# A change to a kernel

A Trainium2 kernel in raw Bass. Each change is traced through the code before it is run; then its result is given, and at the end why.

## The inputs

The reference program's inputs, by name, type and shape:

~~~text
x: float32 [1250, 1024]
src: int32 [41250]
dst: int32 [41250]
edge_weight: float32 [41250]
L0_gnn_bias: float32 [1024]
L0_mix_W_qkv: float32 [1024, 3072]
L0_mix_qn_w: float32 [1024]
L0_mix_kn_w: float32 [1024]
L0_mix_W_out: float32 [1024, 1024]
L0_mix_b_out: float32 [1024]
L0_ffn_norm_scale: float32 [1024]
L0_ffn_gate_w: float32 [1024, 8]
L0_ffn_gate_b: float32 [8]
L0_ffn_mlp1_w: float32 [8, 1024, 512]
L0_ffn_mlp1_b: float32 [8, 512]
L0_ffn_mlp2_w: float32 [8, 256, 1024]
L0_ffn_mlp2_b: float32 [8, 1024]
~~~

## The kernel

This version passes the check below. Parts that the changes do not touch are left out, as marked.

~~~python
from contextlib import ExitStack
import concourse.bass as bass
from concourse import mybir
F32 = mybir.dt.float32
F16 = mybir.dt.float16
I32 = mybir.dt.int32
U32 = mybir.dt.uint32
ALU = mybir.AluOpType
ACT = mybir.ActivationFunctionType
AX = mybir.AxisListType
ENG = mybir.EngineType
P = 128
N, D = 1250, 1024
TT = 125
NT = N // TT
KT = D // P
# ... lines 17 to 20 left out
BIAS = 2 * HID + D
# ... lines 22 to 25 left out
WINDOWS = D // WIN
# ... lines 27 to 35 left out
PIECE = 2048
# ... lines 37 to 44 left out
SX = 32.0
# ... lines 46 to 52 left out
A_AT = 40000
B_AT = A_AT + 65536
C_AT = B_AT + 32768
S_AT = C_AT + 32768
TOP = 212800
def build_gps_layer(nc, x, edges, gnn_bias, w_qkv, qn_w, kn_w, w_flat, b_out,
# ... lines 59 to 63 left out
    with ExitStack() as ctx:
        arena = ctx.enter_context(nc.sbuf_tensor("arena", [P, TOP // 4], F32))
# ... lines 66 to 68 left out
        sem = lambda name: ctx.enter_context(nc.semaphore(name))
        def view(at, shape, dt=F32):
            size = 2 if dt == F16 else 4
            n = 1
            for s in shape:
                n *= s
            assert at % 4 == 0 and at + n * size <= TOP, (at, shape)
            v = arena[:, at // 4:at // 4 + -(-n * size // 4)]
            if dt != F32:
                v = v.bitcast(dt)
            v = v[:, 0:n]
            if len(shape) == 2:
                v = v.rearrange("p (a b) -> p a b", a=shape[0])
            if len(shape) == 3:
                v = v.rearrange("p (a b c) -> p a b c", a=shape[0], b=shape[1])
            return v
        class Place:
            def __init__(self, at, end):
                self.at, self.end = at, end
            def __call__(self, shape, dt=F32):
# ... lines 89 to 91 left out
                v = view(self.at, shape, dt)
                self.at += -(-n // 32) * 32
                assert self.at <= self.end, (self.at, self.end)
                return v
        S = Place(S_AT, TOP)
        ident = S([P])
        ones = S([P])
        upper = S([P])
        zeros = S([P], F16)
        col_iota = S([P, 2], F16)
# ... lines 102 to 108 stand in the diff
        one_hot_at = S.at
# ... lines 110 to 115 stand in the diff
        wkv = view(A_AT, [2, KT, 2048], F16)
        ut = view(A_AT, [KT, N])
        ut16 = view(A_AT, [KT, 2 * NT // 2, AW], F16)
# ... lines 119 to 122 left out
        after_q = tail.at
        wq = [wq_first, tail([2, KT, P], F16)]
        acc_lo_part = [tail([8 * P], F16) for _ in range(6)]
        tail.at = after_q + 4 * KT * P
# ... lines 127 to 130 left out
        w_acc = view(C_AT, [WINDOWS * P])
        C = Place(C_AT, S_AT)
        edges_all = view(C_AT, [9 * P + 6], I32)
        src_i = C([3, P], I32); dst_i = C([3, P], I32)
        ew = C([3, P]); prev_i = C([3, 2], I32)
        assert C.at == C_AT + 9 * P * 4 + 32
# ... lines 137 to 142 left out
        step_iota = C([STEPS])
        win_pick = C([3, STEPS])
        win_f = C([STEPS])
# ... lines 146 to 152 stand in the diff
        vt_ = [B([PAIRS, 130], F16) for _ in range(2)]
        junk = B([512], F16)
        xs = [B([D]) for _ in range(2)] + xs_late
        B.at = B_AT + 2 * PIECE * 4
        acc_lo_part += [B([8 * P], F16) for _ in range(2)]
        wo = view(B_AT, [2, KT, D], F16)
        acc_hi_part = view(table_at, [WINDOWS // 8, 8 * P], F16)
        T = Place(table_at, TOP)
        xm = [T([D]) for _ in range(2)]
        tm = [T([D]) for _ in range(2)]
        xn2 = T([D])
# ... lines 164 to 167 left out
        after_quarter = T.at
        bias_b = T([D]); scale_b = T([D])
# ... lines 170 to 178 left out
        C = Place(C_AT, S_AT)
        bias = C([3 * BIAS])
# ... lines 181 to 185 left out
        rows = [T2([D]) for _ in range(2)]
        row_idx = [T2([1], I32) for _ in range(2)]
        rowT = [T2([2, KT, P], F16) for _ in range(2)]
        ysb = [T2([D]) for _ in range(2)]
# ... lines 190 to 200 left out
        place_hot = R([2 * NT, P], F16); block_token = R([2 * NT, BLOCKS], F16); block_hot = R([2 * NT, BLOCKS])
        R2 = Place(A_AT, A_AT + 40000)
        block_p = R2([2, 2 * NT, BLOCKS], F16); p_hl = R2([2, 2 * NT], F16)
# ... lines 204 to 212 stand in the diff
        part_out = [sem(f"part_out{h}") for h in range(2)]
        table_mm = sem("table_mm"); table_step = sem("table_step"); table_read = sem("table_read"); table_done = sem("table_done")
        knw_in = sem("knw_in"); qn_in = sem("qn_in"); qn_ready = sem("qn_ready"); acc_zero = sem("acc_zero")
        t_whole = sem("t_whole");
        kv_mm = sem("kv_mm"); k_sq = sem("k_sq"); kw_ready = sem("kw_ready"); k_hi = sem("k_hi")
        k_ss = sem("k_ss"); k_sd = sem("k_sd"); k_rs = sem("k_rs"); v_hi = sem("v_hi")
        v_lo = sem("v_lo"); kv_used = sem("kv_used")
        hot_ready = sem("hot_ready"); hot_key = sem("hot_key"); step_mm = sem("step_mm"); acc_done = sem("acc_done")
        dve_step = sem("dve_step"); act_step = sem("act_step"); pool_step = sem("pool_step")
        kv_zero = sem("kv_zero"); kvn_ready = sem("kvn_ready"); kvt_psum = sem("kvt_psum"); kvt_hi = sem("kvt_hi"); kvt_ready = sem("kvt_ready")
        qk_ready = sem("qk_ready"); q_sq = sem("q_sq"); m_mm = sem("m_mm"); m_hi = sem("m_hi"); m_done = sem("m_done")
# ... lines 224 to 253 left out
        START = 1
# ... lines 255 to 257 left out
            def done(self, ins):
                self.n += 1
                ins.then_inc(self.s, 1)
                self.eng.wait_ge(self.s, self.base + self.n)
# ... lines 262 to 275 left out
        kv_rows = w_qkv.rearrange("(k p) c -> p k c", p=P)
        def wkv_part(l, m):
# ... lines 278 to 285 stand in the diff
            return list(range(a, a + HALVES_OF[i]))
        def half_rows(ref, n):
# ... lines 288 to 290 left out
        Q_AT = {}
        for u in range(11):
            if u in (1, 3, 5, 7, 9, 10):
                Q_AT[u, "mid"] = KV_GROUPS + len(Q_AT)
            Q_AT[u, "end"] = KV_GROUPS + len(Q_AT)
        assert len(Q_AT) == Q_GROUPS
# ... lines 297 to 319 left out
        def _(sp):
            def load_x(i):
                if i >= 4:
                    sp.wait_ge(xt_psum, 2 * (i - 3))
# ... lines 324 to 332 stand in the diff
            load_wkv(2)
# ... lines 334 to 347 stand in the diff
                    sp.wait_ge(wkv_lo, 8)
                else:
# ... lines 350 to 357 left out
            def load_wq(t, h):
                if t > 0:
                    sp.wait_ge(q_mm, 6 * t + 3 * h - 3)
                for hl in range(2):
                    sp.dma_start(wq[h][:, hl].rearrange("p k c -> p (k c)"), split_dram[hl, t, :, h * D:(h + 1) * D]).then_inc(wq_in[h], 16)
            def load_wo(hl):
                for m in range(N_PIECE_O):
                    sp.dma_start(wo[:, hl, 2 * m:2 * m + 2, :], split_dram[hl, N_PIECE_Q + m].rearrange("p (k c) -> p k c", c=D)).then_inc(wo_in[hl], 16)
            def load_wg():
                for half in range(2):
                    for hl in range(2):
                        sp.dma_start(wg[:, hl, :, half * 512:half * 512 + 512],
                                     wg_dram[hl].rearrange("(k p c) -> p k c", p=P, c=D)[:, :, half * 512:half * 512 + 512]).then_inc(wg_in[half], 16)
            for i in range(NT):
                for n in halves(i):
                    if n == 2 * EARLY - 1:
                        sp.wait_ge(kv_mm, 4 * NT)
# ... lines 375 to 386 left out
            sp.wait_ge(kv_used, START + NT)
# ... lines 388 to 450 left out
            def load_bias(e, s):
                at = e % 3 * BIAS
                sp.dma_start(bias[:, at:at + 2 * HID], mlp1_b[e * 2 * HID:(e + 1) * 2 * HID].partition_broadcast(P)).then_inc(s, 16)
                sp.dma_start(bias[:, at + 2 * HID:at + BIAS], mlp2_b[e * D:(e + 1) * D].partition_broadcast(P)).then_inc(s, 16)
# ... lines 455 to 467 left out
            sp.wait_ge(gate_done, START + NT)
# ... lines 469 to 475 left out
            for e in range(3, E):
                done = sp.value_load(base_i[0:1, e - 2:e - 1], min_val=1, max_val=BLOCKS)
                sp.wait_ge(y_ready, START + done)
# ... lines 479 to 484 left out
        def _(pool):
            st = Steps(pool, pool_step)
            for s in (at_done,):
                pool.sem_inc(s, START)
# ... lines 489 to 499 left out
            pool.memset(zeros, 0.0).then_inc(consts, 1)
# ... lines 501 to 504 left out
            pool.wait_ge(kv_mm, 4 * NT)
            pool.memset(kvn, 0.0).then_inc(kv_zero, 1)
            pool.wait_ge(kv_used, START + NT)
# ... lines 508 to 512 left out
            def attend_lo(j, g, unit):
                pool.wait_ge(at_hi, unit + 1)
                pool.tensor_tensor(ut16[:, j, bass.ds(2 * g + 1, 1), :].rearrange("p o n -> p (o n)"), att[j % 2],
                                   ut16[:, j, bass.ds(2 * g, 1), :].rearrange("p o n -> p (o n)"), ALU.subtract).then_inc(at_done, 1)
# ... lines 517 to 519 left out
            pool.tensor_tensor(bias_b, bias_b, tm[1], ALU.add).then_inc(mixc_ready, 1)
            pool.wait_ge(mixc_ready, 1)
            def mix_in(i, h, t):
                pool.wait_ge(xm_in[h], 32 * (t + 1))
                pool.tensor_tensor(xm[h][0:TT], xm[h][0:TT], bias_b[0:TT], ALU.add).then_inc(xb_ready, 1)
            def mix_out(i, h):
                pool.wait_ge(t_ready, i + 1)
                pool.tensor_tensor(xm[h][0:TT], xm[h][0:TT], xn2[0:TT], ALU.add).then_inc(base_ready, 1)
# ... lines 528 to 554 left out
            for e in range(E - 1):
                for c, at in enumerate(([o // 2 for o in slot_off], [0, BIAS, 2 * BIAS])):
                    pool.memset(moves[:, c, e:e + 1], float(at[(e + 1) % 3] - at[e % 3])).then_inc(route_iota, 1)
# ... lines 558 to 565 left out
            def add_block(b, s):
# ... lines 567 to 572 left out
                pool.indirect_dma_start(out=out, out_offset=bass.IndirectOffsetOnAxis(ap=to_idx[s], axis=0), in_=ysb[s], in_offset=None,
                                        compute_op=ALU.add).then_inc(y_added, 16)
# ... lines 575 to 591 left out
        def _(pe):
            for s in (kv_used, gate_mm):
                pe.sem_inc(s, START)
            pe.wait_ge(consts, 11)
            rows_of = [P, P, LAST_ROWS]
            def first_counts():
                pe.wait_ge(table_step, 1)
                for r in range(3):
                    for q in range(r):
                        pe.matmul(bank[7][:, r:r + 1], ones[0:rows_of[q], :], n_win[0:rows_of[q], q:q + 1], start=(q == 0), stop=False)
                    mm = pe.matmul(bank[7][:, r:r + 1], upper[0:rows_of[r], :], n_win[0:rows_of[r], r:r + 1], start=(r == 0), stop=True)
                mm.then_inc(table_mm, 1)
# ... lines 604 to 609 left out
            def xt_half(i, half):
                o = bank[xt_bank(i, half)]
                for k in range(4):
                    mm = pe.transpose(o[:, k * TT:(k + 1) * TT], xs[i % 4][0:TT, (4 * half + k) * P:(4 * half + k + 1) * P], ident[0:TT, 0:TT])
                mm.then_inc(xt_psum, 1)
            def kv_unit(i, b, c0):
                for k in range(KT):
                    for n, (l, r) in enumerate(((0, 0), (0, 1), (1, 0))):
                        mm = pe.matmul(bank[b][0:TT, :], xt[:, l, k, tok(i)], wkv[:, r, k, c0:c0 + 512],
                                       start=(k == 0 and n == 0), stop=(k == KT - 1 and n == 2))
                mm.then_inc(kv_mm, 1)
            def kv_sums():
                for p in range(PAIRS):
                    for l, r in ((0, 0), (0, 1), (1, 0)):
                        mm = pe.matmul(bank[3 + p // 3][:, (p % 3) * 130:(p % 3) * 130 + 129], kt_[l][0:TT, p * P:(p + 1) * P],
                                       vt_[r][0:TT, p, 0:129], start=False, stop=False, skip_group_check=True)
                mm.then_inc(kv_used, 1)
# ... lines 627 to 631 left out
            def steps(n, zero_with, slot=None):
# ... lines 633 to 636 left out
                pe.wait_ge(acc_done, START + n)
                for half in range(2):
                    pe.matmul(bank[6 + half], zeros, zero_with, start=True, stop=False, skip_group_check=True)
                for j in range(G):
                    lo, key_hi, key_lo = (one_hot[h][:, m, :].rearrange("p (a k j) -> p a k j", a=G // 2, j=2)[:, j // 2, :, j % 2] for m in range(3))
                    o = windows[:, bass.ds(slot[j], P)]
# ... lines 643 to 660 stand in the diff
            pe.wait_ge(wkv_lo, 8)
            pe.wait_ge(kw_ready, 2)
            kv_unit(0, 1, 1536)
            any_kv = wkv[:, 0, 0, 0:512]
            pe.wait_ge(xt_done, 4)
            kv_unit(1, 0, 0)
            for b in range(3):
# ... lines 668 to 686 stand in the diff
            for i in range(2, NT):
                n = 4 * (i - 2)
                pe.wait_ge(xt_done, 2 * i + 2)
                kv_unit(i, 0, 0)
                slot = step_slots(n)
                pe.wait_ge(v_lo, 2 * i)
                kv_sums()
                steps(n, any_kv, slot)
# ... lines 695 to 701 stand in the diff
                steps(n + 2, any_kv)
                if i + 1 < NT:
                    pe.wait_ge(xt_done, 2 * i + 3)
                    xt_half(i + 1, 1)
                pe.wait_ge(kw_ready, 2 * i + 2)
                kv_unit(i, 1, 1536)
# ... lines 708 to 724 left out
            def sums_of_squares(g):
                pe.wait_ge(q_split, START + 3 * (KT - 1) + g + 1)
                pe.matmul(bank[SQUARES[g]][:, 0:GRP[g][1]], ones, qss[:, g, 0:GRP[g][1]], start=True, stop=True).then_inc(eps_mm, 1)
            def attend_unit(j, g, unit, early=False):
                if early:
                    pe.wait_ge(eps_ready, 1)
                if unit >= 2:
                    pe.wait_ge(at_f, START + unit - 1)
                pe.matmul(bank[unit_bank(unit)][:, 0:AW], head_mask, ut[:, j, g * AW:(g + 1) * AW], start=True, stop=True).then_inc(at_mm, 1)
            any_x = xt[:, 0, 0, 0:512]
            def q_units(t, first=False, last=False):
                for u in range(6):
# ... lines 737 to 740 left out
                    pe.wait_ge(q_evac, START + 6 * t + (max(u - 2, 0) if isinstance(t, int) and t == 0 else u - 2))
# ... lines 742 to 781 left out
            pe.wait_ge(acc_done, START + GROUPS)
            pe.wait_ge(wg_in[0], 32)
            pe.wait_ge(q_evac, START + 3 * KT)
# ... lines 785 to 791 left out
            pe.wait_ge(at_f, START + 4)
# ... lines 793 to 798 left out
            pe.wait_ge(at_done, START + PAIRS)
# ... lines 800 to 802 left out
            def mix_tile(i, h, t, attend=True):
# ... lines 804 to 808 left out
                if h == 0:
                    pe.wait_ge(at_done, START + PAIRS * (t + 1))
# ... lines 811 to 822 left out
            def gate_logits(i):
                pe.wait_ge(tt_done, 2 * (i + 1))
                pe.wait_ge(gate_done, START + i)
# ... lines 826 to 869 left out
            def down(b):
                off = pe.value_load(blk_i[0:1, bass.ds(b, 1)], min_val=0, max_val=TOP // 2 - 12288)
                pe.wait_ge(a_done, b + 1)
                pe.wait_ge(y_ready, START + b)
# ... lines 874 to 902 left out
        def _(act_e):
            a_ = act_e
            st = Steps(a_, act_step)
            for s in (q_evac,):
                a_.sem_inc(s, START)
            a_.wait_ge(consts, 11)
            a_.activation(tiny[:, 7:8], eps_x, ACT.Sqrt)
# ... lines 910 to 920 stand in the diff
                    a_.wait_ge(wkv_lo, 8)
                a_.wait_ge(stage_in[n % 2], 16 * (n // 2 + 1))
# ... lines 923 to 932 stand in the diff
                a_.activation(vt_[0][0:TT, 4 * c:4 * c + 4, 0:P], bank[2 - c][0:TT, :].rearrange("p (a b) -> p a b", b=P),
                              ACT.Copy, scale=tiny[0:TT, 4:5]).then_inc(v_hi, 1)
# ... lines 935 to 1004 stand in the diff
                    a_.activation(kvt[:, 0, 4 * b * P:4 * (b + 1) * P], bank[3 + b][:, :], ACT.Copy).then_inc(kvt_hi, 1)
            def fold_hi(n):
                k, half = divmod(n, 2)
                a_.wait_ge(m_mm, n + 1)
                a_.activation(wo[:, 0, k, half * 512:half * 512 + 512], bank[fold_bank(n)][:, :], ACT.Copy, scale=FOLD).then_inc(m_hi, 1)
            a_.wait_ge(qk_ready, 1)
            def acc_part_hi(k):
                a_.activation(acc_hi_part[:, k, :], w_acc[:, k * D:(k + 1) * D], ACT.Copy).then_inc(acc_hi, 1)
            def eps_part(g):
# ... lines 1014 to 1016 left out
                a_.activation(eps_row[:, GRP[g][0]:sum(GRP[g])], bank[SQUARES[g]][:, 0:GRP[g][1]], ACT.Sqrt, bias=eps_den, scale=64e-12 / D).then_inc(eps_ready, 1)
            def attend_hi(j, g, unit):
                a_.wait_ge(at_f, START + unit + 1)
                a_.activation(ut16[:, j, 2 * g, :], att[j % 2], ACT.Copy).then_inc(at_hi, 1)
            def q_turn(t, first=False, last=False):
                for u in range(6):
# ... lines 1023 to 1027 left out
                    a_.wait_ge(q_split, START + max(6 * t + u - 1, 0))
                    a_.activation(usq[u % 2][:, 0:n], bank[u % 3][:, 0:n], ACT.Square, scale=1.0 / (SX * SW)).then_inc(q_sq, 1)
                    a_.activation(ut[:, 2 * t + h, a:a + n], bank[u % 3][:, 0:n], ACT.Relu, scale=ks_sum[:, 2 * t + h:2 * t + h + 1]).then_inc(q_evac, 1)
# ... lines 1031 to 1039 left out
                    for k in splits(6 * t + u):
                        if k == 0:
                            a_.wait_ge(acc_done, START + GROUPS)
# ... lines 1043 to 1049 left out
            def mix_sqrt(i, h):
                a_.wait_ge(stat2_ready, 2 * i + 1)
                a_.activation(ln_sd[0:TT, h, :], ln_mv[0:TT, h, 1:2], ACT.Sqrt, bias=eps_b[0:TT]).then_inc(sd2_ready, 1)
                a_.wait_ge(stat2_ready, 2 * i + 2)
                a_.activation(tiny[0:TT, 1:2], tiny[0:TT, 0:1], ACT.Sqrt, bias=eps_t[0:TT], scale=1.0 / (ST * ST)).then_inc(sd2_ready, 1)
            def tt_copy(i):
                a_.wait_ge(tt_psum, i + 1)
                a_.wait_ge(gate_mm, START + i)
                for b in range(2):
                    a_.activation(tt[:, 4 * b:4 * b + 4, :], bank[4 + b][:, 0:4 * TT].rearrange("p (k n) -> p k n", n=TT), ACT.Copy).then_inc(tt_done, 1)
            def quarter_split(q):
# ... lines 1061 to 1063 left out
                a_.activation(quarter_part[q % 2][:, 0, :], quarter[q % 2], ACT.Copy, scale=SW).then_inc(quarter_hi, 1)
# ... lines 1065 to 1092 left out
            def row_hi(b, s, first=False):
# ... lines 1094 to 1096 left out
                for q in range(2):
                    a_.activation(rowT[s][:, 0, 4 * q:4 * q + 4, :], bank[2 + 2 * s + q][:, :].rearrange("p (k n) -> p k n", n=P), ACT.Copy).then_inc(rt_hi, 1)
            def act_hi(b):
                a_.wait_ge(at_psum, b + 1)
                a_.wait_ge(y_mm, b)
                a_.activation(actT[:, 0, :, :], bank[7][:, 0:2 * P].rearrange("p (k n) -> p k n", n=P), ACT.Copy).then_inc(a_hi, 1)
            def sigmoid(b):
                a_.wait_ge(glu_ready, b + 1)
                a_.wait_ge(act_ready, b)
                a_.activation(sg, glu, ACT.Sigmoid, scale=1.702).then_inc(sg_ready, 1)
            def scale_y(b, s):
                a_.wait_ge(y_ready, START + b + 1)
                a_.activation(ysb[s], ysb[s], ACT.Copy, scale=p_of[:, bass.ds(b, 1)]).then_inc(y_scaled, 1)
# ... lines 1110 to 1129 left out
        def _(v):
            st = Steps(v, dve_step)
            for s in (at_f, gate_done, y_ready, acc_done, q_split):
                v.sem_inc(s, START)
            v.wait_ge(consts, 11)
            flat = lambda a: a.rearrange("p a b -> p (a b)")
            def window_counts():
                v.wait_ge(table_in, 16)
                st.done(v.tensor_scalar(flat(hi_i), flat(src_i), 7, None, ALU.logical_shift_right))
                st.done(v.tensor_copy(flat(hi_f), flat(hi_i)))
                st.done(v.tensor_scalar(flat(hi_i), flat(src_i), P - 1, None, ALU.bitwise_and))
                v.tensor_copy(flat(lo_c), flat(hi_i))
                v.tensor_scalar(flat(big), flat(hi_f), float(D // P), 16384.0, ALU.is_ge, ALU.mult)
                st.done(v.tensor_copy(flat(key_c), flat(dst_i)))
                st.done(v.scalar_tensor_tensor(flat(key_c), flat(key_c), float(D // P), flat(hi_f), ALU.mult, ALU.add))
                st.done(v.tensor_tensor(flat(key_c), flat(key_c), flat(big), ALU.add))
                for c, col in ((0, 0), (1, P - 1)):
                    ins = v.tensor_scalar(ends_i[:, :, c], dst_i[:, :, col], 4, None, ALU.logical_shift_right)
                st.done(ins)
                st.done(v.tensor_scalar(prev_w, prev_i[:, :, 1], 4, None, ALU.logical_shift_right))
                st.done(v.tensor_scalar(w_prev, prev_w, float(WINDOWS - 1), 1.0, ALU.min, ALU.add))
                st.done(v.tensor_scalar(w_first, ends_i[:, :, 0], float(WINDOWS - 1), None, ALU.min))
                st.done(v.tensor_tensor(w_first, w_first, w_prev, ALU.min))
                st.done(v.tensor_scalar(w_last, ends_i[:, :, 1], float(WINDOWS - 1), None, ALU.min))
                v.scalar_tensor_tensor(n_win, w_last, 1.0, w_first, ALU.add, ALU.subtract).then_inc(table_step, 1)
            def window_picks():
# ... lines 1156 to 1159 left out
                for r in range(3):
                    st.done(v.tensor_scalar(pick[:, r, :], step_iota, first[:, r:r + 1], None, ALU.is_ge))
                    st.done(v.scalar_tensor_tensor(pick[:, r, :], step_iota, past[:, r:r + 1], pick[:, r, :], ALU.is_lt, ALU.mult))
                    ins = v.scalar_tensor_tensor(win_pick[:, r, :], step_iota, shift[:, r:r + 1], pick[:, r, :], ALU.add, ALU.mult)
# ... lines 1164 to 1168 left out
            def read_keys():
# ... lines 1170 to 1172 left out
                v.tensor_tensor(wlo, wsc, whi16, ALU.subtract)
                st.done(v.tensor_scalar(base_f, by_group(win_f)[:, :, 0], float(WINDOWS - G), None, ALU.min))
                v.tensor_scalar(base_at, base_f, float(P), None, ALU.mult)
                st.done(v.tensor_tensor(by_group(slot_f0), by_group(win_f), base_f.unsqueeze(2).to_broadcast([P, GROUPS + 2, G]), ALU.subtract))
                v.tensor_scalar(slot_at, slot_f0, 0.0, float(P), ALU.max, ALU.mult)
                v.wait_ge(table_mm, 5)
# ... lines 1179 to 1196 stand in the diff
                                xt[:, 0, 4 * half:4 * half + 4, tok(i)], ALU.subtract).then_inc(xt_done, 1)
            def wkv_part_lo(m):
                v.wait_ge(wkv_hi, m + 1)
                v.scalar_tensor_tensor(wkv_part(1, m), wide_part(m), SW, wkv_part(0, m), ALU.mult, ALU.subtract).then_inc(wkv_lo, 1)
            pairs_of = lambda a: a.rearrange("p (a k j) -> p a k j", a=G // 2, j=2)
            columns = col_iota.unsqueeze(1).to_broadcast([P, G // 2, P, 2])
            def make(n):
                s = n % 2
                cols = lambda a: a[:, n * G:(n + 1) * G].rearrange("p (a j) -> p a j", j=2).unsqueeze(2).to_broadcast([P, G // 2, P, 2])
                key_hot = pairs_of(one_hot[s][:, 1, :])
                v.tensor_tensor(key_hot, columns, cols(key16), ALU.is_equal).then_inc(hot_key, 1)
                v.tensor_tensor(pairs_of(one_hot[s][:, 0, :]), columns, cols(lo16), ALU.is_equal)
                v.wait_ge(hot_key, 2 * n + 1)
                v.tensor_tensor(pairs_of(one_hot[s][:, 2, :]), key_hot, cols(wlo), ALU.mult).then_inc(hot_key, 1)
                v.wait_ge(hot_key, 2 * n + 2)
                v.tensor_tensor(key_hot, key_hot, cols(whi16), ALU.mult).then_inc(hot_ready, 1)
            def accumulate(n):
                s = n % 2
                _, at = nc.values_load_multi_w_load_instructions(
                    base_at[0:1, bass.ds(n, 1)], engines=(ENG.DVE,), min_val=0, max_val=(WINDOWS - G) * P,
                    skip_runtime_bounds_check_because="the table clips the first window of a group to WINDOWS - G")
# ... lines 1218 to 1319 stand in the diff
                v.wait_ge(kv_used, START + NT)
                for b in range(3):
# ... lines 1322 to 1325 left out
                st.done(v.reciprocal(ks_inv, ks_sum))
# ... lines 1327 to 1329 left out
                for b in range(3):
                    n = min(3, PAIRS - 3 * b)
                    for r0 in (0, 64):
                        ins = v.tensor_tensor(kvn[r0:r0 + 64, 3 * b:3 * b + n, r0:r0 + 64],
                                              bank[3 + b][r0:r0 + 64, 0:390].rearrange("p (a b) -> p a b", b=130)[:, 0:n, r0:r0 + 64],
                                              ks_inv[r0:r0 + 64, 3 * b:3 * b + n].unsqueeze(2).to_broadcast([64, n, 64]), ALU.mult)
# ... lines 1336 to 1342 left out
            def fold_lo(n):
# ... lines 1344 to 1346 left out
                v.scalar_tensor_tensor(wo[:, 1, k, c], bank[fold_bank(n)][:, :], FOLD, wo[:, 0, k, c], ALU.mult, ALU.subtract).then_inc(m_done, 1)
            def acc_part_lo(k):
                v.wait_ge(acc_hi, k + 1)
                v.tensor_tensor(acc_lo_part[k], w_acc[:, k * D:(k + 1) * D], acc_hi_part[:, k, :], ALU.subtract).then_inc(acc_lo, 1)
            def q_unit(t, u):
# ... lines 1352 to 1354 left out
                v.wait_ge(q_split, START + 6 * t + u)
                v.tensor_tensor(qss[:, g, 0:n], qss[:, g, 0:n], usq[u % 2][:, 0:n], ALU.add).then_inc(q_split, 1)
            def attend_unit(j, g, unit):
# ... lines 1358 to 1362 left out
                if unit >= 2:
                    v.wait_ge(at_done, START + unit - 1)
                st.done(v.tensor_tensor(a, o[:, 0:AW], eps_row[:, cols], ALU.add))
                st.done(v.reciprocal(a, a))
                v.scalar_tensor_tensor(a, ut[:, j, cols], SQ, a, ALU.mult, ALU.mult).then_inc(at_f, 1)
            def q_turn(t, first=False, last=False):
# ... lines 1369 to 1375 stand in the diff
                    if first and u == 3:
                        kvt_lo()
# ... lines 1378 to 1392 left out
            def add_half(i, h, half):
# ... lines 1394 to 1397 left out
                v.scalar_tensor_tensor(xm[h][0:TT, c], o[0:TT, :], 1.0 / (SX * SW), xm[h][0:TT, c], ALU.mult, ALU.add).then_inc(x1_half, 1)
            def mix_norm(i, t, h):
# ... lines 1400 to 1403 left out
                v.bn_aggr(ln_mv[0:TT, h, :], ln_st[0:TT, h, :]).then_inc(stat2_ready, 1)
                v.wait_ge(sd2_ready, 2 * i + 1)
                st.done(v.reciprocal(ln_rs[0:TT, h, :], ln_sd[0:TT, h, :]))
                v.tensor_scalar(tiny[0:TT, 0:1], ln_mv[0:TT, h, 1:2], ln_rs[0:TT, h, :], ln_rs[0:TT, h, :], ALU.mult, ALU.mult).then_inc(stat2_ready, 1)
                v.wait_ge(base_ready, i)
                v.tensor_scalar(xn2[0:TT], xm[h][0:TT], ln_mv[0:TT, h, 0:1], ln_rs[0:TT, h, :], ALU.subtract, ALU.mult).then_inc(xn2_ready, 1)
# ... lines 1410 to 1413 left out
                v.scalar_tensor_tensor(tm[h][0:TT], xn2[0:TT], tiny[0:TT, 2:3], scale_b[0:TT], ALU.mult, ALU.mult).then_inc(t_ready, 1)
            def gate(i):
                v.wait_ge(gate_mm, START + i + 1)
                v.scalar_tensor_tensor(logits[0:TT, bass.ds(i, 1), :].rearrange("p a b -> p (a b)"), bank[6][0:TT, 0:E], 1.0 / ST, gate_bias[0:TT],
                                       ALU.mult, ALU.add).then_inc(gate_done, 1)
            def quarter_split(q):
                v.wait_ge(quarter_hi, q + 1)
                v.scalar_tensor_tensor(quarter_part[q % 2][:, 1, :], quarter[q % 2], SW, quarter_part[q % 2][:, 0, :], ALU.mult, ALU.subtract).then_inc(quarter_lo, 1)
# ... lines 1422 to 1466 left out
            v.wait_ge(gate_done, START + NT)
# ... lines 1468 to 1474 left out
            v.tensor_tensor(pe_[0:TT], top_v[0:TT, :, 1], top_v[0:TT, :, 0], ALU.subtract).then_inc(route_exp, 1)
# ... lines 1476 to 1479 left out
            v.tensor_tensor(flat(both[0:TT]), flat(oh[0][0:TT]), flat(oh[1][0:TT]), ALU.add).then_inc(route_mm, 1)
# ... lines 1481 to 1523 left out
            v.tensor_scalar(tok_of, bank[4][:, 0:BLOCKS], -1.0, 0.0, ALU.add, ALU.max).then_inc(tokens_ready, 1)
# ... lines 1525 to 1545 left out
            def swiglu(b):
                at = v.value_load(bias_i[0:1, bass.ds(b, 1)], min_val=0, max_val=2 * BIAS)
# ... lines 1548 to 1560 left out
            def evac_y(b, s):
                at = v.value_load(bias_i[0:1, bass.ds(b, 1)], min_val=0, max_val=2 * BIAS)
# ... lines 1563 to 1630 left out
~~~

## The check

Each version is built for the chip and then run in the instruction-level simulator with its race detector on. The run must end, and the outputs must be finite and agree with the reference within bounds. A version can fail by a data race, a semaphore race, a deadlock, NaN or inf, wrong values, a read of memory that it has not written, or a refusal by the build. The simulator fills memory that was never written with NaN and refuses most reads of bytes that still belong to an earlier tile.

## Change 1, to the kernel above

~~~diff
--- before.py
+++ after.py
@@ -102,7 +102,7 @@
         eps_x = S([1]); eps_k = S([1]); eps_den = S([1]); eps_b = S([1]); eps_t = S([1])
         qnw = S([KT])
         ks_sum = S([PAIRS]); ks_inv = S([PAIRS])
-        ln_st = S([2, 12]); ln_mv = S([2, 2]); ln_sd = S([2, 1]); ln_rs = S([2, 1]); tiny = S([8])
+        ln_st = S([2, 12]); ln_mv = S([2, 2]); ln_sd = S([2, 1]); ln_rs = S([2, 1]); tiny = S([8]); row_st = S([2, 8])
         table_at = S.at
         key16 = S([STEPS], F16); lo16 = S([STEPS], F16); whi16 = S([STEPS], F16); wlo = S([STEPS], F16)
         slot_at = S([STEPS], I32); base_at = S([GROUPS + 2], I32)
@@ -110,6 +110,7 @@
         one_hot = [S([3, G * P], F16) for _ in range(2)]
         stage_at = S.at
         stage = [S([HALF]) for _ in range(2)]
+        xs_late_at = S.at
         xs_late = [S([D]) for _ in range(2)]
         wq_first = S([2, KT, P], F16)
         xt = view(XNT_AT, [2, KT, N], F16)
@@ -146,7 +147,7 @@
         wsc = C([STEPS])
         B = Place(B_AT, C_AT)
         part = [B([2, HALF], F16) for _ in range(2)]
-        wide = [view(one_hot_at, [PIECE]), view(stage_at, [PIECE]), view(B_AT, [PIECE])]
+        wide = [view(one_hot_at, [PIECE]), view(stage_at, [PIECE]), view(B_AT, [PIECE]), view(xs_late_at, [PIECE])]
         knw = B([D])
         kw = B([512])
         kt_ = [B([D], F16) for _ in range(2)]
@@ -204,9 +205,9 @@
         prob = R([2, NT]); pe_ = R([NT]); pden = R([NT]); idx_f = R([NT, E])
         passed = sem("passed"); table_in = sem("table_in"); consts = sem("consts")
         x_in = [sem(f"x_in{b}") for b in range(4)]
-        xn_ready = sem("xn_ready"); stat_ready = sem("stat_ready"); sd_ready = sem("sd_ready")
+        xn_first = sem("xn_first"); xn_ready = sem("xn_ready"); row_sum = sem("row_sum"); row_mean = sem("row_mean"); row_sq = sem("row_sq"); row_var = sem("row_var"); row_sd = sem("row_sd"); row_rs = sem("row_rs"); stat_ready = sem("stat_ready"); sd_ready = sem("sd_ready")
         xt_psum = sem("xt_psum"); xt_hi = sem("xt_hi"); xt_done = sem("xt_done")
-        wide_in = [sem(f"wide_in{b}") for b in range(3)]
+        wide_in = [sem(f"wide_in{b}") for b in range(4)]
         wkv_hi = sem("wkv_hi"); wkv_lo = sem("wkv_lo")
         stage_in = [sem(f"stage_in{h}") for h in range(2)]
         part_hi = sem("part_hi"); piece_done = sem("piece_done")
@@ -278,8 +279,8 @@
             q, below = divmod(m, 2)
             return wkv[:, l, 4 * below:4 * below + 4, q * 512:(q + 1) * 512]
         def wide_part(m):
-            return wide[m % 3].rearrange("p (k c) -> p k c", k=4)
-        HALVES_OF = [0, 6, 5, 5, 5, 5, 5, 5, 4, 4]
+            return wide[m % 4].rearrange("p (k c) -> p k c", k=4)
+        HALVES_OF = [0, 4] + [5] * (NT - 2)
         assert sum(HALVES_OF) == 2 * EARLY
         def halves(i):
             a = sum(HALVES_OF[0:i])
@@ -324,9 +325,9 @@
                 tile_dma(sp, xs[i % 4], x_rows[i], x_in[i % 4])
             def load_wkv(m):
                 q, below = divmod(m, 2)
-                if m >= 3:
-                    sp.wait_ge(wkv_lo, m - 2)
-                sp.dma_start(wide_part(m), kv_rows[:, 4 * below:4 * below + 4, D + q * 512:D + (q + 1) * 512]).then_inc(wide_in[m % 3], 16)
+                if m >= 4:
+                    sp.wait_ge(wkv_lo, m - 3)
+                sp.dma_start(wide_part(m), kv_rows[:, 4 * below:4 * below + 4, D + q * 512:D + (q + 1) * 512]).then_inc(wide_in[m % 4], 16)
             load_x(0)
             load_wkv(0)
             load_wkv(1)
@@ -334,14 +335,11 @@
             load_x(1)
             sp.dma_start(edges_all, edges).then_inc(table_in, 16)
             sp.dma_start(knw, kn_w.partition_broadcast(P)).then_inc(knw_in, 16)
-            load_wkv(3)
-            load_wkv(4)
-            load_x(2)
-            load_wkv(5)
-            load_x(3)
-            for m in (6, 7):
+            for m in range(3, KT):
                 load_wkv(m)
-            load_x(4)
+            sp.wait_ge(wkv_lo, KT)
+            for i in (2, 3, 4):
+                load_x(i)
             sp.dma_start(qnw, qn_w).then_inc(qn_in, 16)
             def ask(n):
                 if n < 2:
@@ -643,18 +641,17 @@
                     pe.matmul(o, key_hi, lo, start=False, stop=False, skip_group_check=True)
                     mm = pe.matmul(o, key_lo, lo, start=False, stop=False, skip_group_check=True)
                 mm.then_inc(step_mm, 1)
-            pe.wait_ge(xn_ready, 1)
+            pe.wait_ge(xn_first, 1)
             xt_half(0, 0)
             xt_half(0, 1)
             pe.wait_ge(xt_done, 2)
             pe.wait_ge(wkv_lo, 2)
             kv_unit(0, 0, 0)
-            first_counts()
             pe.wait_ge(wkv_lo, 4)
             kv_unit(0, 1, 512)
             pe.wait_ge(wkv_lo, 6)
             kv_unit(0, 2, 1024)
-            pe.wait_ge(xn_ready, 2)
+            pe.wait_ge(xn_ready, 1)
             pe.wait_ge(kw_ready, 1)
             xt_half(1, 0)
             xt_half(1, 1)
@@ -668,19 +665,20 @@
                 pe.matmul(bank[3 + b][:, :], zeros, any_kv, start=True, stop=False, skip_group_check=True)
             pe.wait_ge(v_lo, 2)
             kv_sums()
+            first_counts()
+            kv_unit(1, 1, 512)
+            pe.wait_ge(xn_ready, 2)
+            pe.wait_ge(kw_ready, 3)
+            xt_half(2, 0)
             pe.wait_ge(table_step, 2)
             table_column(3, 7)
             table_column(2, 6)
-            kv_unit(1, 1, 512)
+            kv_unit(1, 2, 1024)
+            pe.wait_ge(xt_done, 5)
+            xt_half(2, 1)
             pe.wait_ge(table_read, 1)
             table_column(0, 6)
             table_column(1, 7)
-            pe.wait_ge(xn_ready, 3)
-            pe.wait_ge(kw_ready, 3)
-            xt_half(2, 0)
-            kv_unit(1, 2, 1024)
-            pe.wait_ge(xt_done, 5)
-            xt_half(2, 1)
             pe.wait_ge(kw_ready, 4)
             kv_unit(1, 1, 1536)
             pe.wait_ge(table_done, 1)
@@ -695,7 +693,7 @@
                 kv_unit(i, 1, 512)
                 steps(n + 1, any_kv)
                 if i + 1 < NT:
-                    pe.wait_ge(xn_ready, i + 2)
+                    pe.wait_ge(xn_ready, i + 1)
                     pe.wait_ge(kw_ready, 2 * i + 1)
                     xt_half(i + 1, 0)
                 kv_unit(i, 2, 1024)
@@ -910,11 +908,31 @@
             def xt_hi_half(i, half):
                 a_.wait_ge(xt_psum, 2 * i + half + 1)
                 a_.activation(xt[:, 0, 4 * half:4 * half + 4, tok(i)], bank[xt_bank(i, half)][:, 0:4 * TT].rearrange("p (k n) -> p k n", n=TT), ACT.Copy).then_inc(xt_hi, 1)
-            def ln_sqrt(i):
-                a_.wait_ge(stat_ready, i + 1)
-                a_.activation(ln_sd[0:TT, i % 2, :], ln_mv[0:TT, i % 2, 1:2], ACT.Sqrt, bias=eps_x[0:TT], scale=1.0 / (SX * SX)).then_inc(sd_ready, 1)
+            def first_sqrt():
+                a_.wait_ge(stat_ready, 1)
+                a_.activation(ln_sd[0:TT, 0, :], ln_mv[0:TT, 0, 1:2], ACT.Sqrt, bias=eps_x[0:TT], scale=1.0 / (SX * SX)).then_inc(sd_ready, 1)
+            def row_sums(i):
+                b, st_ = i % 4, row_st[0:TT, i % 2, :]
+                a_.wait_ge(x_in[b], 32 * (i // 4 + 1))
+                a_.activation(xs[b][0:TT], xs[b][0:TT], ACT.Copy, accum_out=st_[:, 0:1]).then_inc(row_sum, 1)
+                a_.wait_ge(row_sum, i)
+                a_.activation(st_[:, 1:2], st_[:, 0:1], ACT.Copy, scale=-1.0 / D).then_inc(row_mean, 1)
+                a_.wait_ge(row_mean, i)
+                for half in range(2):
+                    if half == 1:
+                        a_.wait_ge(row_sq, 2 * i - 1)
+                    a_.activation(junk[0:TT], xs[b][0:TT, half * 512:half * 512 + 512], ACT.Square, bias=st_[:, 1:2],
+                                  accum_out=st_[:, 2 + half:3 + half]).then_inc(row_sq, 1)
+            def row_root(i):
+                st_ = row_st[0:TT, i % 2, :]
+                a_.wait_ge(row_var, i)
+                a_.activation(st_[:, 5:6], st_[:, 4:5], ACT.Sqrt, bias=eps_x[0:TT], scale=1.0 / (D * SX * SX)).then_inc(row_sd, 1)
+            def row_norm(i):
+                b, st_ = i % 4, row_st[0:TT, i % 2, :]
+                a_.wait_ge(row_rs, i)
+                a_.activation(xs[b][0:TT], xs[b][0:TT], ACT.Identity, bias=st_[:, 7:8], scale=st_[:, 6:7]).then_inc(xn_ready, 1)
             def wkv_part_hi(m):
-                a_.wait_ge(wide_in[m % 3], 16 * (m // 3 + 1))
+                a_.wait_ge(wide_in[m % 4], 16 * (m // 4 + 1))
                 a_.activation(wkv_part(0, m), wide_part(m), ACT.Copy, scale=SW).then_inc(wkv_hi, 1)
             def piece_hi(n):
                 if n < 2:
@@ -923,10 +941,12 @@
                 if n >= 2:
                     a_.wait_ge(part_out[n % 2], 32 * (n // 2))
                 a_.activation(part[n % 2][:, 0, :], stage[n % 2], ACT.Copy, scale=SW).then_inc(part_hi, 1)
-            def k_half(i, c):
+            def k_square(i, c):
                 a_.wait_ge(kv_mm, 4 * i + c + 1)
                 a_.activation(junk[0:TT], bank[c][0:TT, :], ACT.Square, accum_out=tiny[0:TT, c:c + 1]).then_inc(k_sq, 1)
+            def k_relu(i, c):
                 a_.wait_ge(kw_ready, 2 * i + c + 1)
+                a_.wait_ge(kv_used, START + i)
                 a_.activation(kt_[0][0:TT, c * 512:(c + 1) * 512], kw[0:TT], ACT.Relu).then_inc(k_hi, 1)
             def v_half(i, c):
                 a_.wait_ge(kv_mm, 4 * i + 3 + c)
@@ -935,70 +955,87 @@
             def k_root(i):
                 a_.wait_ge(k_ss, i + 1)
                 a_.activation(tiny[0:TT, 3:4], tiny[0:TT, 2:3], ACT.Sqrt, bias=eps_k[0:TT], scale=2.0 ** -20).then_inc(k_sd, 1)
-            ln_sqrt(0)
+            first_sqrt()
             wkv_part_hi(0)
             for half in range(2):
                 xt_hi_half(0, half)
             for m in (1, 2):
                 wkv_part_hi(m)
-            ln_sqrt(1)
-            for m in (3, 4):
-                wkv_part_hi(m)
-            k_half(0, 0)
-            for m in (5, 6):
-                wkv_part_hi(m)
-            k_half(0, 1)
+            row_sums(1)
+            wkv_part_hi(3)
+            row_root(1)
+            wkv_part_hi(4)
+            row_norm(1)
+            k_square(0, 0)
+            wkv_part_hi(5)
+            k_relu(0, 0)
+            wkv_part_hi(6)
+            k_square(0, 1)
             wkv_part_hi(7)
+            k_relu(0, 1)
             k_root(0)
-            ln_sqrt(2)
             for half in range(2):
                 xt_hi_half(1, half)
             a_.wait_ge(k_rs, 1)
             for c in range(2):
                 v_half(0, c)
+            row_sums(2)
+            row_root(2)
+            row_norm(2)
+            def zero_sums(k):
+                a_.activation(w_acc[:, k * D:(k + 1) * D].rearrange("p (a b) -> p a b", b=P), zeros.unsqueeze(1).to_broadcast([P, KT, P]), ACT.Copy).then_inc(acc_zero, 1)
             hs = halves(1)
+            k_square(1, 0)
+            k_relu(1, 0)
+            row_sums(3)
             for n in hs[0:2]:
                 piece_hi(n)
-            k_half(1, 0)
+            a_.wait_ge(row_sq, 6)
+            k_square(1, 1)
+            k_relu(1, 1)
+            k_root(1)
+            xt_hi_half(2, 0)
+            row_root(3)
+            a_.wait_ge(k_rs, 2)
+            v_half(1, 0)
             for n in hs[2:4]:
                 piece_hi(n)
-            k_half(1, 1)
-            k_root(1)
-            for n in hs[4:6]:
-                piece_hi(n)
-            xt_hi_half(2, 0)
-            a_.wait_ge(k_rs, 2)
-            v_half(1, 0)
             xt_hi_half(2, 1)
-            ln_sqrt(3)
+            row_norm(3)
             a_.wait_ge(table_done, 1)
-            def zero_sums(k):
-                a_.activation(w_acc[:, k * D:(k + 1) * D].rearrange("p (a b) -> p a b", b=P), zeros.unsqueeze(1).to_broadcast([P, KT, P]), ACT.Copy).then_inc(acc_zero, 1)
             for k in range(2):
                 zero_sums(k)
             v_half(1, 1)
             for k in range(2, KT):
                 zero_sums(k)
+            piece_hi(halves(2)[0])
             for i in range(2, NT):
-                n, hs = 4 * (i - 2), halves(i)
-                k_half(i, 0)
-                piece_hi(hs[0])
-                k_half(i, 1)
+                hs = halves(i)
+                k_square(i, 0)
+                k_relu(i, 0)
+                piece_hi(hs[1])
+                if i + 2 < NT:
+                    row_sums(i + 2)
+                    a_.wait_ge(row_sq, 2 * (i + 2))
+                k_square(i, 1)
+                k_relu(i, 1)
                 k_root(i)
-                piece_hi(hs[1])
+                if i + 2 < NT:
+                    row_root(i + 2)
                 if i + 1 < NT:
                     xt_hi_half(i + 1, 0)
+                piece_hi(hs[2])
                 a_.wait_ge(k_rs, i + 1)
                 v_half(i, 0)
-                piece_hi(hs[2])
                 if i + 1 < NT:
                     xt_hi_half(i + 1, 1)
                 piece_hi(hs[3])
                 if i + 2 < NT:
-                    ln_sqrt(i + 2)
+                    row_norm(i + 2)
                 v_half(i, 1)
-                for m in hs[4:]:
-                    piece_hi(m)
+                piece_hi(hs[4])
+                if i + 1 < NT:
+                    piece_hi(halves(i + 1)[0])
             def kvt_copy():
                 a_.wait_ge(kvt_psum, 1)
                 for b in range(2):
@@ -1179,18 +1216,24 @@
                 v.scalar_tensor_tensor(key16, win_f, -float(P), bank[6][:, 0:STEPS], ALU.mult, ALU.add)
                 v.tensor_copy(lo16, bank[7][:, 0:STEPS]).then_inc(table_done, 1)
                 v.wait_ge(table_done, 1)
-            def stats(i):
-                b, h = i % 4, i % 2
-                v.wait_ge(x_in[b], 32 * (i // 4 + 1))
-                v.bn_stats(ln_st[0:TT, h, 0:6], xs[b][0:TT, 0:512])
-                st.done(v.bn_stats(ln_st[0:TT, h, 6:12], xs[b][0:TT, 512:1024]))
+            def first_norm():
+                v.wait_ge(x_in[0], 32)
+                v.bn_stats(ln_st[0:TT, 0, 0:6], xs[0][0:TT, 0:512])
+                st.done(v.bn_stats(ln_st[0:TT, 0, 6:12], xs[0][0:TT, 512:1024]))
                 apart(v)
-                v.bn_aggr(ln_mv[0:TT, h, :], ln_st[0:TT, h, :]).then_inc(stat_ready, 1)
-            def norm(i):
-                b, h = i % 4, i % 2
-                v.wait_ge(sd_ready, i + 1)
-                st.done(v.reciprocal(ln_rs[0:TT, h, :], ln_sd[0:TT, h, :]))
-                v.tensor_scalar(xs[b][0:TT], xs[b][0:TT], ln_mv[0:TT, h, 0:1], ln_rs[0:TT, h, :], ALU.subtract, ALU.mult).then_inc(xn_ready, 1)
+                v.bn_aggr(ln_mv[0:TT, 0, :], ln_st[0:TT, 0, :]).then_inc(stat_ready, 1)
+                v.wait_ge(sd_ready, 1)
+                st.done(v.reciprocal(ln_rs[0:TT, 0, :], ln_sd[0:TT, 0, :]))
+                v.tensor_scalar(xs[0][0:TT], xs[0][0:TT], ln_mv[0:TT, 0, 0:1], ln_rs[0:TT, 0, :], ALU.subtract, ALU.mult).then_inc(xn_first, 1)
+            def row_variance(i):
+                st_ = row_st[0:TT, i % 2, :]
+                v.wait_ge(row_sq, 2 * i)
+                v.tensor_tensor(st_[:, 4:5], st_[:, 2:3], st_[:, 3:4], ALU.add).then_inc(row_var, 1)
+            def row_scale(i):
+                st_ = row_st[0:TT, i % 2, :]
+                v.wait_ge(row_sd, i)
+                st.done(v.reciprocal(st_[:, 6:7], st_[:, 5:6]))
+                v.tensor_tensor(st_[:, 7:8], st_[:, 1:2], st_[:, 6:7], ALU.mult).then_inc(row_rs, 1)
             def xt_lo_half(i, half):
                 v.wait_ge(xt_hi, 2 * i + half + 1)
                 v.tensor_tensor(xt[:, 1, 4 * half:4 * half + 4, tok(i)], bank[xt_bank(i, half)][:, 0:4 * TT].rearrange("p (k n) -> p k n", n=TT),
@@ -1218,102 +1261,113 @@
                 v.wait_ge(step_mm, n + 1)
                 v.wait_ge(acc_done, START + n)
                 v.tensor_tensor(w_acc[:, bass.ds(at[0], G * P)], windows[:, :], w_acc[:, bass.ds(at[0], G * P)], ALU.add).then_inc(acc_done, 1)
+            def accumulate_make(n):
+                accumulate(n)
                 if n + 2 < GROUPS:
                     make(n + 2)
             def piece_lo(n):
                 h = n % 2
                 v.wait_ge(part_hi, n + 1)
                 v.scalar_tensor_tensor(part[h][:, 1, :], stage[h], SW, part[h][:, 0, :], ALU.mult, ALU.subtract).then_inc(piece_done, 1)
-            def k_half(i, c):
+            def k_weighted(i, c):
                 v.wait_ge(k_sq, 2 * i + c + 1)
                 v.scalar_tensor_tensor(kw[0:TT], bank[c][0:TT, :], 1.0 / SW, knw[0:TT, c * 512:(c + 1) * 512], ALU.mult, ALU.mult).then_inc(kw_ready, 1)
+            def k_low(i, c):
                 v.wait_ge(k_hi, 2 * i + c + 1)
-                st.done(v.scalar_tensor_tensor(kt_[1][0:TT, c * 512:(c + 1) * 512], kw[0:TT], 0.0, kt_[0][0:TT, c * 512:(c + 1) * 512], ALU.max, ALU.subtract))
+                v.scalar_tensor_tensor(kt_[1][0:TT, c * 512:(c + 1) * 512], kw[0:TT], 0.0, kt_[0][0:TT, c * 512:(c + 1) * 512], ALU.max, ALU.subtract)
             def v_half(i, c):
                 v.wait_ge(v_hi, 2 * i + c + 1)
                 v.scalar_tensor_tensor(vt_[1][0:TT, 4 * c:4 * c + 4, 0:P], bank[2 - c][0:TT, :].rearrange("p (a b) -> p a b", b=P),
                                        tiny[0:TT, 4:5], vt_[0][0:TT, 4 * c:4 * c + 4, 0:P], ALU.mult, ALU.subtract).then_inc(v_lo, 1)
+            def k_sum():
+                v.tensor_tensor(tiny[0:TT, 2:3], tiny[0:TT, 0:1], tiny[0:TT, 1:2], ALU.add).then_inc(k_ss, 1)
             def norm_of_k(i):
-                v.tensor_tensor(tiny[0:TT, 2:3], tiny[0:TT, 0:1], tiny[0:TT, 1:2], ALU.add).then_inc(k_ss, 1)
                 v.wait_ge(k_sd, i + 1)
                 st.done(v.reciprocal(tiny[0:TT, 4:5], tiny[0:TT, 3:4]))
                 st.done(v.tensor_scalar(tiny[0:TT, 5:6], tiny[0:TT, 4:5], SX * SW, None, ALU.mult))
                 st.done(v.tensor_scalar(vt_[0][0:TT, :, P], ones[0:TT, 0:PAIRS], tiny[0:TT, 5:6], None, ALU.mult))
                 v.scalar_tensor_tensor(vt_[1][0:TT, :, P], ones[0:TT, 0:PAIRS], tiny[0:TT, 5:6], vt_[0][0:TT, :, P], ALU.mult, ALU.subtract).then_inc(k_rs, 1)
-            stats(0)
-            norm(0)
+            first_norm()
             wkv_part_lo(0)
             for half in range(2):
                 xt_lo_half(0, half)
-            wkv_part_lo(1)
-            stats(1)
-            wkv_part_lo(2)
-            norm(1)
-            window_counts()
-            for m in (3, 4):
+            for m in (1, 2):
                 wkv_part_lo(m)
+            row_variance(1)
+            wkv_part_lo(3)
+            row_scale(1)
+            wkv_part_lo(4)
             v.wait_ge(knw_in, 16)
-            k_half(0, 0)
-            for m in (5, 6):
-                wkv_part_lo(m)
-            k_half(0, 1)
+            k_weighted(0, 0)
+            wkv_part_lo(5)
+            k_low(0, 0)
+            wkv_part_lo(6)
+            k_weighted(0, 1)
+            k_sum()
             wkv_part_lo(7)
+            k_low(0, 1)
             norm_of_k(0)
-            stats(2)
             for half in range(2):
                 xt_lo_half(1, half)
-            norm(2)
             for c in range(2):
                 v_half(0, c)
+            window_counts()
+            row_variance(2)
+            k_weighted(1, 0)
+            row_scale(2)
+            k_low(1, 0)
             window_picks()
+            row_variance(3)
             hs = halves(1)
-            for n in hs[0:2]:
-                piece_lo(n)
-            v.wait_ge(kv_used, START + 1)
-            k_half(1, 0)
+            k_weighted(1, 1)
+            k_sum()
+            piece_lo(hs[0])
+            k_low(1, 1)
+            norm_of_k(1)
+            row_scale(3)
+            xt_lo_half(2, 0)
+            piece_lo(hs[1])
             read_windows()
+            v_half(1, 0)
             for n in hs[2:4]:
                 piece_lo(n)
-            k_half(1, 1)
-            norm_of_k(1)
-            for n in hs[4:6]:
-                piece_lo(n)
+            xt_lo_half(2, 1)
             read_keys()
-            xt_lo_half(2, 0)
             make(0)
-            stats(3)
-            v_half(1, 0)
-            xt_lo_half(2, 1)
-            norm(3)
+            v_half(1, 1)
             make(1)
-            v_half(1, 1)
             v.wait_ge(acc_zero, KT)
             for i in range(2, NT):
                 n, hs = 4 * (i - 2), halves(i)
-                v.wait_ge(kv_used, START + i)
-                k_half(i, 0)
+                k_weighted(i, 0)
+                piece_lo(hs[0])
+                k_low(i, 0)
                 accumulate(n)
-                piece_lo(hs[0])
-                k_half(i, 1)
+                make(n + 2)
+                if i + 2 < NT:
+                    row_variance(i + 2)
+                k_weighted(i, 1)
+                k_sum()
+                piece_lo(hs[1])
+                k_low(i, 1)
+                accumulate(n + 1)
                 norm_of_k(i)
-                accumulate(n + 1)
+                if i + 2 < NT:
+                    row_scale(i + 2)
                 if i + 1 < NT:
                     xt_lo_half(i + 1, 0)
-                piece_lo(hs[1])
+                make(n + 3)
+                piece_lo(hs[2])
                 v_half(i, 0)
                 accumulate(n + 2)
-                if i + 2 < NT:
-                    stats(i + 2)
-                piece_lo(hs[2])
                 if i + 1 < NT:
                     xt_lo_half(i + 1, 1)
-                if i + 2 < NT:
-                    norm(i + 2)
+                make(n + 4)
                 piece_lo(hs[3])
                 v_half(i, 1)
                 accumulate(n + 3)
-                for m in hs[4:]:
-                    piece_lo(m)
+                make(n + 5)
+                piece_lo(hs[4])
             v.wait_ge(qn_in, 16)
             v.tensor_scalar(qnw, qnw, 1.0 / SW, None, ALU.mult).then_inc(qn_ready, 1)
             def key_sums():
@@ -1369,7 +1423,7 @@
                 for u in range(6):
                     for at in ("mid", "end"):
                         if (6 * t + u, at) in Q_AT:
-                            accumulate(Q_AT[6 * t + u, at])
+                            accumulate_make(Q_AT[6 * t + u, at])
                     if last and u >= 4:
                         attend_unit(2 * u - 8, 0, 2 * u - 8)
                     q_unit(t, u)
~~~

### Trace

1. Hunks in order.
- S gains `row_st` ([2, 8], 64 bytes), so `table_at` and all after it move.
- `xs_late_at` names the bytes of `xs[2]`, `xs[3]`; `wide` gets a fourth view there.
- New semaphores: `xn_first`, `row_sum`, `row_mean`, `row_sq`, `row_var`, `row_sd`, `row_rs`, `wide_in[3]`.
- `wide_part` goes modulo 4; `HALVES_OF` becomes 0, 4, then eight fives.
- SP: `load_wkv` waits `m - 3`; x tiles 2 to 4 load after `wkv_lo` 8.
- PE: `xn_first` for tile 0, `xn_ready` shifted by one; `first_counts` and the table columns move later (banks 6, 7).
- ACT: row statistics and normalisation come here; `k_half` splits into `k_square` and `k_relu`; the order changes.
- DVE: `first_norm`, `row_variance`, `row_scale`; `k_half` splits into `k_weighted` and `k_low`, `st.done` is dropped there, `k_sum` is separate; `make` leaves `accumulate`; the order changes.
- The q phase calls `accumulate_make`.

2. Does `wide[3]` clash with the x tiles? `xs_late` is 2 x 1024 floats, exactly PIECE = 2048. Parts 3 and 7 use it. `sp.wait_ge(wkv_lo, KT)` holds tiles 2 and 3 until all eight parts are consumed. Part 7 waits `wkv_lo` 4, which is part 3 consumed. Its semaphore expects 16 * (7 // 4 + 1) = 32, two loads. These counts agree.

3. Piece counts: 4 + 8 * 5 = 44 and the old 6 + 6 * 5 + 4 + 4 = 44. ACT takes 0,1 then 2,3 then 4, then `hs[1]` to `hs[4]` and the next tile's first. For i = 2 that is 5, 6, 7, 8, then 9. At the last i = 9 there is no next one. DVE takes the same numbers in order.

4. Startup around tile 1. ACT runs `row_sums(1)`, part 3, `row_root(1)`, part 4, `row_norm(1)`, `k_square(0, 0)`. DVE runs `row_variance(1)`, part 3, `row_scale(1)`, part 4, `k_weighted(0, 0)`. `row_norm(1)` needs `row_rs` 1 from `row_scale(1)`, which stands ahead of `k_weighted(0, 0)`. DVE then waits `k_sq` 1, which ACT gives after `row_norm(1)`. PE gives `kv_mm` 1 after `wkv_lo` 2. This stretch moves.

5. Rest of tile 0. ACT: part 5, `k_relu(0, 0)` on `kw_ready` 1 and `kv_used` START, part 6, `k_square(0, 1)`, part 7, `k_relu(0, 1)`, `k_root(0)`. DVE: part 5, `k_low(0, 0)`, part 6, `k_weighted(0, 1)`, `k_sum`, part 7, `k_low(0, 1)`, `norm_of_k(0)`. PE reaches `kv_unit(0, 1, 512)` at `wkv_lo` 4, so `k_sq` 2 arrives. `wkv_lo` 8 arrives and SP loads tiles 2 and 3.

6. Row arithmetic: the two Square passes give the sum of (x - mean)^2. The root takes scale 1/(D * SX^2) with `eps_x`, the same value as before. `row_norm` computes x * rs - mean * rs with Identity, matching func(scale * in + bias) in the Trainium skill's page "ScalarE: Activation LUTs". `row_sq` 2i - 1 orders the two `junk` writes.

7. `k_low` has lost its `st.done`. Who orders `kt_[1]` for PE? PE waits `v_lo`, incremented by later DVE instructions, and `norm_of_k` has own-engine waits after it. `k_weighted(0, 1)` overwrites `kw` after `k_low(0, 0)` read it, with only queue order between them. That is write after read on one FIFO engine; the Trainium skill's VectorE page says the next operation does not start until the pipe empties unless unheld. A small doubt remains here.

8. Tile 2's first appearance, ACT side, after `v_half(0, c)`:
- `row_sums(2)`: increments `row_sq` to 4.
- `row_root(2)`: `a_.wait_ge(row_var, i)` needs 2.
- `row_norm(2)`: `a_.wait_ge(row_rs, i)` needs 2.
- then `k_square(1, 0)`, whose `k_sq` increment is the third.
The definition of `zero_sums` between them issues nothing.

9. DVE side, after `v_half(0, c)`:
- `window_counts()`: `table_in` and its own steps only.
- `row_variance(2)`: `row_sq` 4 is there; gives `row_var` 2.
- `k_weighted(1, 0)`: `v.wait_ge(k_sq, 2 * i + c + 1)` = 3.
- `row_scale(2)`: gives `row_rs` 2.
Can `k_sq` be 3 at that time? Its printed increments are only in `k_square`: (0, 0) and (0, 1) have run, giving 2. The third is `k_square(1, 0)`, behind `row_norm(2)` on ACT. Can `row_rs` be 2? Its only increment is in `row_scale`; `row_scale(1)` gave 1 and the second is behind `k_weighted(1, 0)` on DVE.

10. Could an initial value break this? The START lists are `q_evac` on ACT, `at_f`, `gate_done`, `y_ready`, `acc_done`, `q_split` on DVE, `kv_used` and `gate_mm` on PE, `at_done` on Pool. Neither `k_sq` nor `row_rs` is raised. So ACT stands at `row_rs` >= 2 and DVE at `k_sq` >= 3 on every schedule: each engine executes its waits in order. PE has finished `kv_unit(1, 0, 0)`, so `kv_mm` 5 is present and does not help. PE then goes through `first_counts` and `kv_unit(1, 1, 512)` and stops at `xn_ready` 2.

11. Remaining places. Slots of `row_st`: `row_norm(2)` precedes `row_sums(4)`, so parity reuse is ordered. The loop body has `row_variance(i + 2)` before `k_weighted(i, 1)`, and ACT reaches `k_square(i, 1)` with no `row_rs` wait before it; `row_norm(i + 2)` comes after `row_scale(i + 2)` is reachable. Only the startup for tile 2 has the crossing. The S total has hidden lines and grows 64 bytes; it cannot be formed.

12. Weighing: the cycle of steps 8 to 10 is certain whatever the timing. The `kw` overwrite in step 7 is only a faint possibility and a space refusal is unseen. The forecast is that the run stops with ACT waiting for `row_rs` 2 and DVE for `k_sq` 3.

Verdict before the run: it deadlocks (chance of passing: 3 in 100).

### Result

The version failed with a data race.

~~~text
RaceCondition: Single-core race (core 0)
WRITE(arena) without proper synchronization with prior op READ(arena) which is DVE instruction #18, but this WRITE is only synchronized with DVE instructions through #16.
Prior Instruction I-10111 : DVE TensorScalarPtr wait:S[k_hi]>=1 out=[dt.float16@arena_set+60960:[[106400, 125], [1, 512]]] in=[dt.float32@arena_set+29456:[[53200, 125], [1, 512]], 0, dt.float16@arena_set+59936:[[106400, 125], [1, 512]]] op0=AluOpType.max reverse0=False op1=AluOpType.subtract reverse1=False apply_transpose=False is_tensor_scalar_addr=False is_scalar_tensor_tensor=True is_tensor_tensor_scan=False negate_second_output=False 
Current Instruction I-10115 : DVE TensorScalarPtr wait:S[k_sq]>=2 out=[dt.float32@arena_set+29456:[[53200, 125], [1, 512]]] in=[dt.float32@bank1_set:[[512, 125], [1, 512]], 0.00390625, dt.float32@arena_set+28944:[[53200, 125], [1, 512]]] op0=AluOpType.mult reverse0=False op1=AluOpType.mult reverse1=False apply_transpose=False is_tensor_scalar_addr=False is_scalar_tensor_tensor=True is_tensor_tensor_scan=False negate_second_output=False  update:S[kw_ready]++1
~~~

## Trying a fix

The race named by the message is the one that step 7 left as "a small doubt". DVE instruction #18, waiting `k_hi` 1, is `k_low(0, 0)`, which reads `kw` at 29456. I-10115, waiting `k_sq` 2, is `k_weighted(0, 1)`, which writes the same 512 floats. Between them stands only `wkv_part_lo(6)`, whose wait on `wkv_hi` tells nothing of #18, and `k_square(0, 1)` waits only for PE, so DVE is synchronized through #16. Dropping `st.done` in `k_low` set it off: queue order does not replace that wait. Restoring it inside `k_low` covers every tile, not just this call. The order of steps 8 to 10 is a second fault behind it: `row_norm(2)` waits for `row_scale(2)`, which stands behind `k_weighted(1, 0)`, which waits for `k_square(1, 0)` behind `row_norm(2)`. `row_scale(2)` therefore has to come first.

~~~diff
--- before.py
+++ after.py
@@ -1275,5 +1275,5 @@
             def k_low(i, c):
                 v.wait_ge(k_hi, 2 * i + c + 1)
-                v.scalar_tensor_tensor(kt_[1][0:TT, c * 512:(c + 1) * 512], kw[0:TT], 0.0, kt_[0][0:TT, c * 512:(c + 1) * 512], ALU.max, ALU.subtract)
+                st.done(v.scalar_tensor_tensor(kt_[1][0:TT, c * 512:(c + 1) * 512], kw[0:TT], 0.0, kt_[0][0:TT, c * 512:(c + 1) * 512], ALU.max, ALU.subtract))
             def v_half(i, c):
                 v.wait_ge(v_hi, 2 * i + c + 1)
@@ -1314,6 +1314,6 @@
             window_counts()
             row_variance(2)
+            row_scale(2)
             k_weighted(1, 0)
-            row_scale(2)
             k_low(1, 0)
             window_picks()
~~~

The own-engine wait puts the read of `kw` before `k_weighted(0, 1)` on every path. With `row_scale(2)` first, `row_rs` 2 needs only `row_sd` 2, which ACT gives ahead of `row_norm(2)`; then `k_sq` 3 can arrive. The later printed order for tiles 1 and 2 and the loop shows no further crossing. `st.done` keeps its own count. The risk lies in the left-out table and stage lines, which the first stop hid. Chance of passing: 80 in 100.

The patched version passed the check.

The run confirms that both edits together pass the check; it was not run on a chip. The restored `st.done` cures the fault for the check. It gives up the change's unwaited `k_low`: DVE now waits there before `wkv_part_lo(6)`, and in the loop too, where `norm_of_k` already waits after `k_low(i, 1)`. No run tested the move of `row_scale(2)` alone, and the first run never reached that cycle.

## Why change 1 failed

The deciding rule comes from the message: this checker does not count DVE queue order as synchronization, so a write after a read needs a wait, direct or through other engines, that covers the read's completion, or an explicit drain between the two. Before the change `st.done` gave it by incrementing `dve_step` and waiting on it. The second rule is that engines execute their waits in order, so two engines must not each wait for what stands behind the other's wait.

For this race a chip is likely unharmed (not run). The Trainium skill's PSUM page calls the VectorE queue strict FIFO.

On a chip. Only the checker objects to this; by the code and the pages no harm to the result on a chip follows (not run).

The trace in hindsight. Step 7 found the exact pair and then left it as "A small doubt", and step 12 called it "only a faint possibility". It was assumed that DVE order would satisfy the checker. The removed `st.done`, whose `done` increments and waits on the engine's own semaphore, showed that the passing code ordered these accesses explicitly. Tracing `k_sq` 2 back through ACT to `kw_ready` 1 would have shown that no DVE increment at or after `k_low(0, 0)` is covered.

The cycle in steps 8 to 10 holds on recounting, and the patched version lacks it, since `row_scale(2)` now precedes `k_weighted(1, 0)`. Unlike the race, this cycle does not depend on the checker: each engine would stand at its own wait. The ranking was wrong: the race in tile 0 is met before that stretch.

To carry over. When a change removes a same-engine completion wait such as `st.done` from an instruction that uses a reused buffer, trace which completion the next overwrite's waits really cover. In raw Bass this checker treats uncovered DVE queue order as a race, so rank it by where it comes in the program.
